# Reordering of the two-sequence software pipeline (router, gate exponential, context, scan, top-two) and a staged wait on the expert-weight staging area

A Trainium2 kernel in raw Bass, reviewed for correctness before it was run.

## The reference

~~~python
import numpy as np
import jax
import jax.numpy as jnp
def _softmax(x, axis=-1):
    return jax.nn.softmax(x, axis=axis)
def _gelu(x):
    return jax.nn.gelu(x, approximate=True)
def _silu(x):
    return jax.nn.silu(x)
def _sigmoid(x):
    return jax.nn.sigmoid(x)
def _layernorm(x, axis=-1, eps=1e-05):
    m = jnp.mean(x, axis=axis, keepdims=True)
    v = jnp.var(x, axis=axis, keepdims=True)
    return (x - m) / jnp.sqrt(v + eps)
def _scatter_add(tgt, idx, src, axis=0):
    return tgt.at[idx].add(src)
def _segment_sum(src, seg, n):
    return jax.ops.segment_sum(src, seg, n)
kernel_name = 'mk_lm_tower_d2_tok_ids256_r4_55a10f'
def setup_inputs(seed: int=0):
    np.random.seed(seed)
    _w = jnp.asarray
    def _rec_inputs():
        import jax
        import jax.numpy as jnp
        _rk = jax.random.key(seed)
        x = jax.random.randint(jax.random.fold_in(_rk, 1), (8, 1024), 0, 262137, jnp.int32)
        return x
    x = _rec_inputs()
    def _L0_tok_setup():
        import jax, jax.numpy as jnp
        import numpy as np
        NUM_EMB1 = 128
        NUM_EMB2 = 128
        EMB_DIM = 64
        BATCH, SEQ = (16, 1024)
        key = jax.random.key(seed)
        k1, k2, k3, k4, k5 = jax.random.split(key, 5)
        x = jax.random.randint(k1, (BATCH, SEQ), 0, NUM_EMB1 * NUM_EMB2, dtype=jnp.int64 if jax.config.jax_enable_x64 else jnp.int32)
        emb1 = jax.random.normal(k2, (NUM_EMB1, EMB_DIM), dtype=jnp.float32)
        emb2 = jax.random.normal(k3, (NUM_EMB2, EMB_DIM), dtype=jnp.float32)
        lim = 1.0 / np.sqrt(2 * EMB_DIM)
        W = jax.random.uniform(k4, (EMB_DIM, 2 * EMB_DIM), minval=-lim, maxval=lim, dtype=jnp.float32)
        b = jax.random.uniform(k5, (EMB_DIM,), minval=-lim, maxval=lim, dtype=jnp.float32)
        return {'x': x, 'emb1': emb1, 'emb2': emb2, 'W': W, 'b': b}
    _L0_tok_all = _L0_tok_setup()
    _L0_tok_in = {k: v for k, v in _L0_tok_all.items() if k in ('emb1', 'emb2', 'W', 'b')}
    del _L0_tok_all
    def _L0_attn_setup():
        import jax, jax.numpy as jnp
        import numpy as np
        key = jax.random.key(seed)
        inputs = jax.random.normal(key, (8, 512, 64), dtype=jnp.float32)
        return {'inputs': inputs}
    _L0_attn_all = _L0_attn_setup()
    _L0_attn_in = {k: v for k, v in _L0_attn_all.items() if k in ()}
    del _L0_attn_all
    def _L0_ffn_setup():
        import jax, jax.numpy as jnp
        import numpy as np
        C = 64
        HID = 256
        E = 8
        TEMP = 1.0
        key = jax.random.key(seed)
        ks = jax.random.split(key, 7)
        x = jax.random.normal(ks[0], (8, 4096, C), dtype=jnp.float32)
        W1 = jax.random.normal(ks[1], (C, HID), dtype=jnp.float32) * 0.02
        b1 = jnp.zeros((HID,), dtype=jnp.float32)
        Wg = jax.random.normal(ks[2], (HID, E), dtype=jnp.float32) * 0.02
        bg = jnp.zeros((E,), dtype=jnp.float32)
        Wd = jax.random.normal(ks[3], (E, HID, C), dtype=jnp.float32) * 0.02
        bd = jnp.zeros((E, C), dtype=jnp.float32)
        return {'x': x, 'W1': W1, 'b1': b1, 'Wg': Wg, 'bg': bg, 'Wd': Wd, 'bd': bd}
    _L0_ffn_all = _L0_ffn_setup()
    _L0_ffn_in = {k: v for k, v in _L0_ffn_all.items() if k in ('W1', 'b1', 'Wg', 'bg', 'Wd', 'bd')}
    del _L0_ffn_all
    def _L1_attn_setup():
        import jax, jax.numpy as jnp
        import numpy as np
        D_MODEL = 64
        EXPAND = 2
        D_STATE = 8
        E = D_MODEL * EXPAND
        BATCH = 8
        SEQ = 512
        BN_EPS = 1e-05
        key = jax.random.key(seed)
        ks = jax.random.split(key, 8)
        x = jax.random.normal(ks[0], (BATCH, SEQ, D_MODEL), jnp.float32)
        w1 = jax.random.normal(ks[1], (E, D_MODEL), jnp.float32) * 0.05
        b1 = jnp.zeros((E,), jnp.float32)
        wd = jax.random.normal(ks[2], (E, 1, 5), jnp.float32) * 0.1
        bd = jnp.zeros((E,), jnp.float32)
        gamma = jnp.ones((E,), jnp.float32)
        beta = jnp.zeros((E,), jnp.float32)
        rmean = jnp.zeros((E,), jnp.float32)
        rvar = jnp.ones((E,), jnp.float32)
        A = -jnp.ones((E,), jnp.float32) * 0.5
        Bm = jax.random.normal(ks[3], (E, D_STATE), jnp.float32) * 0.1
        Cm = jax.random.normal(ks[4], (E, D_STATE), jnp.float32) * 0.1
        Dv = jax.random.normal(ks[5], (E,), jnp.float32) * 0.1
        w2 = jax.random.normal(ks[6], (D_MODEL, E), jnp.float32) * 0.05
        b2 = jnp.zeros((D_MODEL,), jnp.float32)
        return dict(x=x, w1=w1, b1=b1, wd=wd, bd=bd, gamma=gamma, beta=beta, rmean=rmean, rvar=rvar, A=A, Bm=Bm, Cm=Cm, Dv=Dv, w2=w2, b2=b2)
    _L1_attn_all = _L1_attn_setup()
    _L1_attn_in = {k: v for k, v in _L1_attn_all.items() if k in ('w1', 'b1', 'wd', 'bd', 'gamma', 'beta', 'rmean', 'rvar', 'A', 'Bm', 'Cm', 'Dv', 'w2', 'b2')}
    del _L1_attn_all
    def _L1_ffn_setup():
        import jax, jax.numpy as jnp
        import numpy as np
        D_IN, D_HID, D_OUT = (64, 128, 64)
        N_EXPERTS, TOP_K = (64, 2)
        B, S = (8, 1024)
        key = jax.random.key(seed)
        ks = jax.random.split(key, 8)
        scale_in = 1.0 / np.sqrt(D_IN)
        scale_hid = 1.0 / np.sqrt(D_HID)
        return {'x': jax.random.normal(ks[0], (B, S, D_IN), dtype=jnp.float32), 'Wr': jax.random.uniform(ks[1], (D_IN, N_EXPERTS), jnp.float32, -scale_in, scale_in), 'br': jax.random.uniform(ks[2], (N_EXPERTS,), jnp.float32, -scale_in, scale_in), 'W1': jax.random.uniform(ks[3], (N_EXPERTS, D_IN, D_HID), jnp.float32, -scale_in, scale_in), 'b1': jax.random.uniform(ks[4], (N_EXPERTS, D_HID), jnp.float32, -scale_in, scale_in), 'W2': jax.random.uniform(ks[5], (N_EXPERTS, D_HID, D_OUT), jnp.float32, -scale_hid, scale_hid), 'b2': jax.random.uniform(ks[6], (N_EXPERTS, D_OUT), jnp.float32, -scale_hid, scale_hid)}
    _L1_ffn_all = _L1_ffn_setup()
    _L1_ffn_in = {k: v for k, v in _L1_ffn_all.items() if k in ('Wr', 'br', 'W1', 'b1', 'W2', 'b2')}
    del _L1_ffn_all
    return {'x': x, 'L0_tok_emb1': _L0_tok_in['emb1'], 'L0_tok_emb2': _L0_tok_in['emb2'], 'L0_tok_W': _L0_tok_in['W'], 'L0_tok_b': _L0_tok_in['b'], 'L0_ffn_W1': _L0_ffn_in['W1'], 'L0_ffn_b1': _L0_ffn_in['b1'], 'L0_ffn_Wg': _L0_ffn_in['Wg'], 'L0_ffn_bg': _L0_ffn_in['bg'], 'L0_ffn_Wd': _L0_ffn_in['Wd'], 'L0_ffn_bd': _L0_ffn_in['bd'], 'L1_attn_w1': _L1_attn_in['w1'], 'L1_attn_b1': _L1_attn_in['b1'], 'L1_attn_wd': _L1_attn_in['wd'], 'L1_attn_bd': _L1_attn_in['bd'], 'L1_attn_gamma': _L1_attn_in['gamma'], 'L1_attn_beta': _L1_attn_in['beta'], 'L1_attn_rmean': _L1_attn_in['rmean'], 'L1_attn_rvar': _L1_attn_in['rvar'], 'L1_attn_A': _L1_attn_in['A'], 'L1_attn_Bm': _L1_attn_in['Bm'], 'L1_attn_Cm': _L1_attn_in['Cm'], 'L1_attn_Dv': _L1_attn_in['Dv'], 'L1_attn_w2': _L1_attn_in['w2'], 'L1_attn_b2': _L1_attn_in['b2'], 'L1_ffn_Wr': _L1_ffn_in['Wr'], 'L1_ffn_br': _L1_ffn_in['br'], 'L1_ffn_W1': _L1_ffn_in['W1'], 'L1_ffn_b1': _L1_ffn_in['b1'], 'L1_ffn_W2': _L1_ffn_in['W2'], 'L1_ffn_b2': _L1_ffn_in['b2']}
def reference(x, L0_tok_emb1, L0_tok_emb2, L0_tok_W, L0_tok_b, L0_ffn_W1, L0_ffn_b1, L0_ffn_Wg, L0_ffn_bg, L0_ffn_Wd, L0_ffn_bd, L1_attn_w1, L1_attn_b1, L1_attn_wd, L1_attn_bd, L1_attn_gamma, L1_attn_beta, L1_attn_rmean, L1_attn_rvar, L1_attn_A, L1_attn_Bm, L1_attn_Cm, L1_attn_Dv, L1_attn_w2, L1_attn_b2, L1_ffn_Wr, L1_ffn_br, L1_ffn_W1, L1_ffn_b1, L1_ffn_W2, L1_ffn_b2):
    import jax
    import jax.numpy as jnp
    def _L0_tok_ref(x, emb1, emb2, W, b):
        import jax, jax.numpy as jnp
        import numpy as np
        NUM_EMB1 = 128
        NUM_EMB2 = 128
        EMB_DIM = 64
        BATCH, SEQ = (16, 1024)
        dim2 = NUM_EMB2
        x1 = emb1[x // dim2]
        x2 = emb2[x % dim2]
        h = jnp.concatenate([x1, x2], axis=-1)
        y = jnp.tanh(jnp.einsum('bsk,dk->bsd', h, W) + b)
        return y
    def _L0_attn_ref(inputs):
        import jax, jax.numpy as jnp
        import numpy as np
        d_k = jnp.asarray(inputs.shape[-1], dtype=inputs.dtype)
        scores = jnp.einsum('bnd,bmd->bnm', inputs, inputs) / jnp.sqrt(d_k)
        weights = jax.nn.softmax(scores, axis=-1)
        context = jnp.einsum('bnm,bmd->bnd', weights, inputs)
        return context
    def _L0_ffn_ref(x, W1, b1, Wg, bg, Wd, bd):
        import jax, jax.numpy as jnp
        import numpy as np
        C = 64
        HID = 256
        E = 8
        TEMP = 1.0
        orig_shape = x.shape
        xf = x.reshape(-1, orig_shape[-1])
        H = jax.nn.gelu(xf @ W1 + b1, approximate=False)
        probs = jax.nn.softmax((H @ Wg + bg) / TEMP, axis=-1)
        assign = jnp.argmax(probs, axis=-1)
        out = jnp.zeros_like(xf)
        for e in range(Wd.shape[0]):
            y = H @ Wd[e] + bd[e]
            sel = (assign == e)[:, None]
            out = out + jnp.where(sel, probs[:, e:e + 1] * y, 0.0)
        return out.reshape(orig_shape)
    def _L1_attn_ref(x, w1, b1, wd, bd, gamma, beta, rmean, rvar, A, Bm, Cm, Dv, w2, b2):
        import jax, jax.numpy as jnp
        import numpy as np
        D_MODEL = 64
        EXPAND = 2
        D_STATE = 8
        E = D_MODEL * EXPAND
        BATCH = 8
        SEQ = 512
        BN_EPS = 1e-05
        xc = jax.nn.silu(jnp.einsum('bld,ed->ble', x, w1) + b1)
        xcc = jnp.transpose(xc, (0, 2, 1))
        y = jax.lax.conv_general_dilated(xcc, wd, window_strides=(1,), padding=[(2, 2)], dimension_numbers=('NCH', 'OIH', 'NCH'), feature_group_count=E)
        y = y + bd[None, :, None]
        scale = gamma * jax.lax.rsqrt(rvar + BN_EPS)
        y = y * scale[None, :, None] + (beta - rmean * scale)[None, :, None]
        y = jax.nn.silu(y)
        x_local = jnp.transpose(y, (0, 2, 1))
        expA = jnp.exp(A)
        def step(h, xt):
            h = expA[None, :, None] * h + xt[:, :, None] * Bm[None]
            yt = jnp.einsum('bes,es->be', h, Cm) + Dv * xt
            return (h, yt)
        h0 = jnp.zeros((x.shape[0], E, D_STATE), x.dtype)
        _, ys = jax.lax.scan(step, h0, jnp.transpose(x_local, (1, 0, 2)))
        out = jnp.transpose(ys, (1, 0, 2))
        out = jnp.einsum('ble,de->bld', out, w2) + b2
        return out
    def _L1_ffn_ref(x, Wr, br, W1, b1, W2, b2):
        import jax, jax.numpy as jnp
        import numpy as np
        D_IN, D_HID, D_OUT = (64, 128, 64)
        N_EXPERTS, TOP_K = (64, 2)
        B, S = (8, 1024)
        Bx, Sx, D = x.shape
        xf = x.reshape(-1, D)
        T = xf.shape[0]
        E = Wr.shape[1]
        logits = xf @ Wr + br
        topk_logits, topk_idx = jax.lax.top_k(logits, TOP_K)
        gates = jax.nn.softmax(topk_logits, axis=1)
        combine = jnp.zeros((T, E), xf.dtype).at[jnp.arange(T)[:, None], topk_idx].add(gates)
        out = jnp.zeros((T, W2.shape[-1]), xf.dtype)
        for e in range(E):
            h = jax.nn.relu(xf @ W1[e] + b1[e])
            y = h @ W2[e] + b2[e]
            out = out + combine[:, e:e + 1] * y
        return out.reshape(Bx, Sx, -1)
    h = _L0_tok_ref(x, L0_tok_emb1, L0_tok_emb2, L0_tok_W, L0_tok_b)
    h = h + _L0_attn_ref(_layernorm(h, axis=-1))
    h = h + _L0_ffn_ref(_layernorm(h, axis=-1), L0_ffn_W1, L0_ffn_b1, L0_ffn_Wg, L0_ffn_bg, L0_ffn_Wd, L0_ffn_bd)
    h = h + _L1_attn_ref(_layernorm(h, axis=-1), L1_attn_w1, L1_attn_b1, L1_attn_wd, L1_attn_bd, L1_attn_gamma, L1_attn_beta, L1_attn_rmean, L1_attn_rvar, L1_attn_A, L1_attn_Bm, L1_attn_Cm, L1_attn_Dv, L1_attn_w2, L1_attn_b2)
    h = h + _L1_ffn_ref(_layernorm(h, axis=-1), L1_ffn_Wr, L1_ffn_br, L1_ffn_W1, L1_ffn_b1, L1_ffn_W2, L1_ffn_b2)
    return h
_drawn_inputs = setup_inputs
def setup_inputs(seed=0):
    import zlib
    import numpy as np
    out = dict(_drawn_inputs(seed))
    spreads = {'L0_ffn_b1': (0.0, 0.8),
     'L0_ffn_bg': (0.0, 0.366),
     'L0_ffn_bd': (0.0, 0.489),
     'L1_attn_b1': (0.0, 0.8),
     'L1_attn_bd': (0.0, 0.8),
     'L1_attn_gamma': (1.0, 0.6),
     'L1_attn_beta': (0.0, 0.8),
     'L1_attn_rmean': (0.0, 0.8),
     'L1_attn_rvar': (1.0, 0.6),
     'L1_attn_A': (-0.5, 0.6),
     'L1_attn_b2': (0.0, 2.0)}
    factors = {'L0_ffn_W1': 8.0,
     'L0_ffn_Wg': 8.0,
     'L0_ffn_Wd': 6.794,
     'L1_attn_w1': 8.0,
     'L1_attn_wd': 8.0,
     'L1_attn_Bm': 6.777,
     'L1_attn_Cm': 8.0,
     'L1_attn_Dv': 5.28,
     'L1_attn_w2': 4.825,
     'L1_ffn_b1': 25.2,
     'L1_ffn_Wr': 8.0,
     'L1_ffn_br': 8.0,
     'L1_ffn_W1': 8.0,
     'L1_ffn_W2': 8.0,
     'L1_ffn_b2': 64.0}
    for name, (base, spread) in spreads.items():
        noise = np.random.default_rng([zlib.crc32(name.encode()), seed]).standard_normal(out[name].shape)
        drawn = base * np.exp(spread * noise) if base else spread * noise
        out[name] = jnp.asarray(drawn.astype(out[name].dtype))
    for name, factor in factors.items():
        out[name] = (out[name] * factor).astype(out[name].dtype)
    return out
~~~

## The kernel before

This version passed the check below.

Parts that the change does not touch are left out, as marked.

~~~python
from contextlib import ExitStack
import concourse.bass as bass
from concourse import mybir
ALU = mybir.AluOpType
ACT = mybir.ActivationFunctionType
AX = mybir.AxisListType.X
F32 = mybir.dt.float32
BF16 = mybir.dt.bfloat16
F16 = mybir.dt.float16
I32 = mybir.dt.int32
U32 = mybir.dt.uint32
P = 128
D = 64
SEQS, SEQ = 8, 1024
T = SEQ // P
HALVES = 2
TH = SEQS * T // HALVES
VOCAB = 128
HID = 256
CH = HID // P
E8 = 8
TAPS = 5
STATE = 8
EX = 64
HID2 = 128
TOP = 2
LN_EPS = 1e-5
BN_EPS = 1e-5
BLOCKS = TH * P * TOP // P + EX
GROUP = 4
GROUPS = BLOCKS // GROUP
SLOTS = BLOCKS * P
W65 = D + 1
PARTS = 3
EX_BITS = 6
STAGE_E = 16
RSQRT_SEED = 0x5F3759DF
def lm_tower(nc, a, out):
    ctx = ExitStack()
    with ctx:
        def sb(name, shape, dt=F32):
            return ctx.enter_context(nc.sbuf_tensor(name, shape, dt))
        def sem(name):
            return ctx.enter_context(nc.semaphore(name))
        idx_dram = nc.dram_tensor("idx_dram", [2, SEQS * SEQ], BF16)
        xs_dram = [nc.dram_tensor(f"xs_dram{h}", [SLOTS, 2 * D], F16) for h in range(HALVES)]
        ys_dram = [nc.dram_tensor(f"ys_dram{h}", [SLOTS, D], F32) for h in range(HALVES)]
        table_parts = sb("table_parts", [VOCAB, 3, 2, D], BF16)
        ffn_w1 = sb("ffn_w1", [P, PARTS, HID], BF16)
        ffn_b1 = sb("ffn_b1", [P, CH])
        ffn_wg = sb("ffn_wg", [P, CH, E8])
        ffn_bg = sb("ffn_bg", [P, E8])
        ffn_wd = sb("ffn_wd", [P, CH, E8, D])
        ffn_bd = sb("ffn_bd", [T * E8, T, D])
        ssm_w1t = sb("ssm_w1t", [P, PARTS, P], BF16)
        ssm_col = sb("ssm_col", [P, 8])
        ssm_taps = sb("ssm_taps", [P, TAPS])
# ... lines 58 to 61 left out
        ssm_b2 = sb("ssm_b2", [P, D])
        moe_wr = sb("moe_wr", [P, PARTS, EX], BF16)
        moe_br = sb("moe_br", [P, EX])
        moe_w1 = sb("moe_w1", [P, PARTS, EX, HID2], BF16)
        moe_b1 = sb("moe_b1", [HID2, EX])
        moe_w2 = sb("moe_w2", [HID2, EX, D])
        ident = sb("ident", [P, P])
        ident16 = sb("ident16", [P, P], F16)
        before = sb("before", [P, P], BF16)
        ones = sb("ones", [P, P], BF16)
        iota_p = sb("iota_p", [P, 1])
# ... lines 73 to 124 left out
        moe_b1r = ering[0:EX, 3, 0:HID2]
        moe_w1f = h_all[:, TH:, :].rearrange("p t d -> p (t d)")[:, 0:STAGE_E * HID2]
        yconv = [ht[:, s, 0, :] for s in range(2)]
        ysilu = [ht[:, s, 1, :] for s in range(2)]
# ... lines 129 to 151 left out
        wide = [ctx.enter_context(nc.psum_tensor(f"wide{i}", [P, 512], F32)) for i in range(4)]
        trp = [ctx.enter_context(nc.psum_tensor(f"trp{i}", [P, 512], F32)) for i in range(2)]
        outp = [ctx.enter_context(nc.psum_tensor(f"outp{i}", [P, 512], F32)) for i in range(2)]
# ... lines 155 to 174 left out
        LN = ("attention", "experts8", "ssm", "router")
# ... lines 176 to 198 left out
        yb_mm, yb_ready = sem("yb_mm"), sem("yb_ready")
        w1_loaded, w1_split, b2_loaded, split_step = sem("w1_loaded"), sem("w1_split"), sem("b2_loaded"), sem("split_step")
        out_ready, out_stored = sem("out_ready"), sem("out_stored")
        N_SETUP_LOADS = 27
        TURNED = (3, 1, 1, 1)
        SJ = 2 * T
        LAST = SEQS - 1
        UNIT_LOOPS = SEQS // 2 - 1
# ... lines 207 to 210 left out
        class Group:
# ... lines 212 to 219 left out
            def tiles(self):
                return slice(self.n * T, (self.n + 1) * T) if self.i is None else bass.ds(self.i * (2 * T) + self.n * T, T)
            def before(self):
                return Group(self.i, self.n - 1)
            def after(self):
# ... lines 225 to 229 left out
        SSM_AT = 7
        ZEROS = SLOTS * D // P // (TH * D)
# ... lines 232 to 256 left out
        def _(sp):
# ... lines 258 to 297 left out
            sp.dma_start(moe_w2[:, :, :], a["L1_ffn_W2"].rearrange("e k n -> k e n")).then_inc(moe_loaded, 16)
            for c in range(EX // STAGE_E):
                if c:
                    sp.wait_ge(w1_split, c)
                w = a["L1_ffn_W1"][c * STAGE_E:(c + 1) * STAGE_E].rearrange("e k n -> k e n")
                for k in range(2):
                    sp.dma_start(moe_w1f[k * D:(k + 1) * D, :].rearrange("p (e n) -> p e n", n=HID2), w).then_inc(w1_loaded, 16)
# ... lines 305 to 310 left out
            for half in range(HALVES):
# ... lines 312 to 317 left out
                def load(i, u):
                    sp.dma_start(xb[:, u, :, :].rearrange("p j d -> p (j d)"),
                                 src[bass.ds(2 * i + u, 1)].rearrange("a p n -> p (a n)")).then_inc(xb_loaded[u], 16)
                def store(i, u, back=0):
                    sp.wait_ge(yb_ready, 2 * i + (half * GROUPS + u + 3 - 2 * back))
                    sp.dma_start(dst[bass.ds(2 * i + (u - 2 * back), 1)].rearrange("a p n -> p (a n)"),
                                 yb[:, u, :, :].rearrange("p j d -> p (j d)")).then_inc(yb_stored[u], 16)
                for u in range(2):
# ... lines 326 to 331 left out
                with sp.Fori(1, n - 1) as i:
                    for u in range(2):
                        sp.wait_ge(xbt_mm, 2 * i + (half * GROUPS + u + 1))
                        load(i + 1, u)
                        store(i, u, back=1)
                for i in (n - 2, n - 1):
                    for u in range(2):
# ... lines 339 to 346 left out
        def _(pool):
            pool.memset(ident[:, :], 0.0).then_inc(consts, 1)
            pool.memset(before[:, :], 1.0).then_inc(consts, 1)
            pool.memset(ones[:, :], 1.0).then_inc(consts, 1)
            pool.wait_ge(consts, 3)
            pool.affine_select(out=ident[:, :], in_=ident[:, :], compare_op=ALU.not_equal, fill=1.0,
                               base=0, pattern=[[-1, P]], channel_multiplier=1).then_inc(consts, 1)
            pool.affine_select(out=before[:, :], in_=before[:, :], compare_op=ALU.is_gt, fill=0.0,
                               base=0, pattern=[[1, P]], channel_multiplier=-1).then_inc(consts, 1)
            pool.iota(iota_p[:, :], [[0, 1]], base=0, channel_multiplier=1,
# ... lines 357 to 365 left out
            at = 0
            for c in range(EX // STAGE_E):
                pool.wait_ge(w1_loaded, 32 * (c + 1))
                for part in range(PARTS):
                    dst = moe_w1[:, part, c * STAGE_E:(c + 1) * STAGE_E, :].rearrange("p e n -> p (e n)")
                    pool.tensor_copy(dst, moe_w1f).then_inc(split_step, 1)
                    at += 1
                    pool.wait_ge(split_step, at)
                    if part < PARTS - 1:
                        pool.tensor_tensor(moe_w1f, moe_w1f, dst, ALU.subtract).then_inc(split_step, 1)
                        at += 1
                        pool.wait_ge(split_step, at)
                pool.sem_inc(w1_split, 1)
            for half in range(HALVES):
                pool.wait_ge(rows_ready, half + 1)
# ... lines 381 to 401 left out
        def _(act):
# ... lines 403 to 422 left out
                        act.wait_ge(pv_done, q.count(SJ, i - 3))
                    act.activation(ering[:, i % 4, :], wide[i % 4][:, :], ACT.Exp, scale=D ** -0.5).then_inc(exp_done, 1)
            def gelu(q):
                for c in range(CH):
                    for g in range(2):
                        b = c * 2 + g
                        act.wait_ge(h_ready, q.count(4, b + 1))
                        act.activation(ht[:, parity(q), c, g * 512:(g + 1) * 512], wide[b][:, :], ACT.Gelu,
                                       bias=ffn_b1[:, c:c + 1]).then_inc(gelu_done, 1)
            def gate_exp(q):
                s = parity(q)
                act.wait_ge(fd_ready, q + 1)
                act.activation(fe[s][:, :, :], fd[s][:, :, :], ACT.Exp).then_inc(fexp_done, 1)
            def selection(q):
                s = parity(q)
                act.wait_ge(selt_mm, q + 1)
                act.activation(selt[s][:, :], outp[s][0:T * E8, 64:64 + P], ACT.Copy).then_inc(selt_done, 1)
            def silu1(q):
                for g in range(2):
                    act.wait_ge(u_ready, q.count(2, g + 1))
                    act.activation(up[:, parity(q), pad + g * 512:pad + (g + 1) * 512], trp[g][:, :], ACT.Silu,
                                   bias=ssm_col[:, 0:1]).then_inc(silu1_done, 1)
            def silu2(q):
                s = parity(q)
                act.wait_ge(conv_done, q + 1)
                act.activation(ysilu[s], yconv[s], ACT.Silu, bias=ssm_bn[:, 1:2], scale=ssm_bn[:, 0:1]).then_inc(silu2_done, 1)
            def save_rows(q):
                act.activation(xn_all[:, q.tiles(), :], xs[parity(q)][:, :, 1:3, :].rearrange("p t k d -> p t (k d)"),
                               ACT.Copy).then_inc(xn_saved, 1)
            def unit(q, front=True, back=True, pre=True):
                prev = q.before()
                if front:
                    evacuate(q, 0)
                    exponentials(q, 0, SSM_AT + 3, earlier=back)
                if back:
                    evacuate(prev, 2)
                    silu1(prev)
                if front:
                    exponentials(q, SSM_AT + 3, 2 * T, earlier=back)
                if back:
                    silu2(prev)
                if front:
                    evacuate(q, 1)
                    gelu(q)
                    gate_exp(q)
                if back:
                    evacuate(prev, 3)
                    save_rows(prev)
                if pre:
                    tanh(q.after())
                if front:
                    selection(q)
            def route(half):
                for k in range(4):
                    act.wait_ge(cnt_mm, 4 * half + k + 1)
                    bank = (trp + outp)[k]
                    act.activation(cnt[:, 16 * k:16 * (k + 1), 1:TH + 1],
                                   bank[:, :].rearrange("p (e t) -> p e t", t=TH), ACT.Copy).then_inc(cnt_ready, 1)
                act.wait_ge(gdiff_ready, half + 1)
                act.activation(gates[:, half * TH:(half + 1) * TH, 2], gates[:, half * TH:(half + 1) * TH, 2],
                               ACT.Exp).then_inc(gexp_done, 1)
            act.wait_ge(setup_done, 1)
            act.wait_ge(bd_loaded, 16 * (2 * CH + T))
            tanh(Group(None, 0))
            unit(Group(None, 0), back=False)
            act.wait_ge(zero_stored, 16 * HALVES * ZEROS)
            with act.Fori(0, UNIT_LOOPS) as i:
                unit(Group(i, 1))
                unit(Group(i, 2))
            route(0)
            unit(Group(None, LAST), pre=False)
            unit(Group(None, SEQS), front=False, pre=False)
            route(1)
            for half in range(HALVES):
                def turned(g):
                    u = parity(g)
                    act.wait_ge(xbt_mm, g + (half * GROUPS + 1))
                    act.activation(xbt[:, u, :], trp[u][:, 0:GROUP * P // 2].bitcast(F16), ACT.Copy).then_inc(xbt_ready, 1)
                def hidden(g):
                    u = parity(g)
                    _, es = experts(act, half, g)
                    act.wait_ge(hb_mm, g + (half * GROUPS + 1))
                    for j, e in enumerate(es):
                        last = act.activation(hbt[:, u, j * P:(j + 1) * P], wide[u][:, j * P:(j + 1) * P], ACT.Relu,
                                              bias=moe_b1[:, bass.ds(e, 1)])
                    last.then_inc(hb_ready, 1)
                pipeline(act, turned, hidden)
        @block.tensor
        def _(pe):
            pe.wait_ge(consts, 9)
            pe.wait_ge(w_loaded, 16 * N_SETUP_LOADS)
            pe.transpose(trp[0][:, 0:P], emb[:, :], ident[:, :]).then_inc(setup_t, 1)
            pe.transpose(trp[0][:, P:P + D], tok_w[:, :], ident[0:D, 0:D]).then_inc(setup_t, 1)
# ... lines 516 to 525 left out
            pe.wait_ge(bd_loaded, 16 * (2 * CH + T))
            def transposes(q, stage, after_ssm=True):
                pe.wait_ge(xn_ready[stage], q + 1)
                if stage == 1 and after_ssm:
                    pe.wait_ge(silu1_done, q.count(2, 0))
                for k in range(TURNED[stage]):
# ... lines 532 to 541 left out
            def by_parts(out_, weights, moving, weights_move=False):
                for part in range(PARTS):
                    w = weights(part)
                    last = pe.matmul(out_, moving if weights_move else w, w if weights_move else moving,
                                     start=(part == 0), stop=(part == PARTS - 1))
                return last
            def embedding(q):
                s = parity(q)
                pe.wait_ge(hot_ready, q + 1)
                for t in range(T):
                    for k in range(2):
                        for part in range(3):
                            last = pe.matmul(outp[s][:, t * D:(t + 1) * D], hot[s][:, k, t * P:(t + 1) * P],
                                             table_parts[:, part, k, :], start=(k + part == 0), stop=(k + part == 3))
                last.then_inc(tok_mm, 1)
            def scores(q, i, earlier):
                s = parity(q)
                if i >= 4:
                    pe.wait_ge(exp_done, q.count(SJ, i - 3))
                elif earlier:
                    pe.wait_ge(d_done, q.count(T, i - 3))
                m, g = i % T, i // T
                pe.matmul(wide[i % 4][:, :], xt[s][:, m * P:(m + 1) * P], xt_high[s][:, g * 512:(g + 1) * 512],
                          start=True, stop=False)
                pe.matmul(wide[i % 4][:, :], xt[s][:, m * P:(m + 1) * P], xt_low[s][:, g * 512:(g + 1) * 512],
                          start=False, stop=True).then_inc(s_ready, 1)
            def weighted(q, i):
                s = parity(q)
                m, g = i % T, i // T
                pe.wait_ge(exp_done, q.count(SJ, i + 1))
                if m == 0 and g == 1:
                    pe.wait_ge(ctx_done, q.count(2, 1))
                for n in range(4):
                    last = pe.matmul(outp[s][:, n * W65:(n + 1) * W65], ering[:, i % 4, n * P:(n + 1) * P],
                                     xn[s][:, m, :], start=(m == 0 and n == 0), stop=(m == T - 1),
                                     skip_group_check=True)
                last.then_inc(pv_done, 1)
            def attention(q, earlier, beside):
                lag = 2
                for i in range(SJ + lag):
                    if i < SJ:
                        scores(q, i, earlier)
                    if i >= lag:
                        weighted(q, i - lag)
                        beside(i - lag)
            def hidden_layer(q, after_ssm):
                s = parity(q)
                transposes(q, 1, after_ssm)
                xt_there(q, 1)
                for c in range(CH):
                    for g in range(2):
                        by_parts(wide[c * 2 + g][:, :], lambda part: ffn_w1[:, part, c * P:(c + 1) * P],
                                 xt[s][:, g * 512:(g + 1) * 512]).then_inc(h_ready, 1)
                pe.wait_ge(gelu_done, q.count(4, 4))
                for t in range(T):
                    for c in range(CH):
                        last = pe.matmul(outp[s][:, t * E8:(t + 1) * E8], ht[:, s, c, t * P:(t + 1) * P],
                                         ffn_wg[:, c, :], start=(c == 0), stop=(c == CH - 1), skip_group_check=True)
                    if t == T - 1:
                        last.then_inc(flog_ready, 1)
                    if t % 2 == 1:
                        expert_layer(q, [t // 2])
            def expert_layer(q, tiles):
                for t in tiles:
                    if t >= 4:
                        pe.wait_ge(d_done, q.count(T, t - 3))
                    for c in range(CH):
                        last = pe.matmul(wide[t % 4][:, :], ht[:, parity(q), c, t * P:(t + 1) * P],
                                         ffn_wd[:, c, :, :].rearrange("p e d -> p (e d)"), start=(c == 0), stop=(c == CH - 1))
                    last.then_inc(d_ready, 1)
            def selection_turned(q):
                s = parity(q)
                pe.wait_ge(selp_ready, q + 1)
                alone(pe)
                pe.transpose(outp[s][0:T * E8, 64:64 + P], selp[s][:, :, :].rearrange("p t e -> p (t e)"), ident[:, :]).then_inc(selt_mm, 1)
            def expert_biases(q):
                s = parity(q)
                pe.wait_ge(selt_done, q + 1)
                pe.matmul(outp[s][:, :], selt[s][:, :], ffn_bd[:, :, :].rearrange("p t d -> p (t d)"),
                          start=True, stop=True).then_inc(bd_ready, 1)
            def ssm_in(q):
                transposes(q, 2)
                xt_there(q, 2)
                for g in range(2):
                    by_parts(trp[g][:, :], lambda part: ssm_w1t[:, part, :],
                             xt[parity(q)][:, g * 512:(g + 1) * 512]).then_inc(u_ready, 1)
            def ssm_out(q):
                s = parity(q)
                pe.wait_ge(scan_done, q + 1)
                for t in range(T):
                    pe.matmul(outp[s][:, t * D:(t + 1) * D], gst[:, s, t * P:(t + 1) * P], ssm_w2bc[:, :],
                              start=True, stop=False)
                    last = pe.matmul(outp[s][:, t * D:(t + 1) * D], ysilu[s][:, t * P:(t + 1) * P], ssm_w2d[:, :],
                                     start=False, stop=True)
                last.then_inc(mout_ready, 1)
            def router(q):
                s = parity(q)
                transposes(q, 3)
                xt_there(q, 3)
                for t in range(T):
                    last = by_parts(outp[s][:, t * EX:(t + 1) * EX], lambda part: moe_wr[:, part, :],
                                    xt[s][:, t * P:(t + 1) * P], weights_move=True)
                last.then_inc(rlog_ready, 1)
            def unit(q, front=True, back=True, pre=True):
                prev = q.before()
                if front:
                    transposes(q, 0)
                    xt_there(q, 0)
                    attention(q, back, lambda i: ssm_in(prev) if back and i == SSM_AT else None)
                elif back:
                    ssm_in(prev)
                if back:
                    ssm_out(prev)
                if front:
                    hidden_layer(q, back)
                if back:
                    router(prev)
                if pre:
                    if back:
                        pe.wait_ge(logits_read, prev + 1)
                    embedding(q.after())
                if front:
                    expert_layer(q, range(4, T))
                    selection_turned(q)
                    expert_biases(q)
            def route(half):
                pe.wait_ge(picks_ready, half + 1)
                for k in range(4):
                    pe.matmul((trp + outp)[k][:, :], ones[:, :],
                              picks[:, :, 16 * k:16 * (k + 1)].rearrange("p t e -> p e t"),
                              start=True, stop=True).then_inc(cnt_mm, 1)
                for k in range(4):
                    pe.matmul(wide[k][:, :], before[:, :], picks[:, 8 * k:8 * (k + 1), :].rearrange("p t e -> p (t e)"),
                              start=True, stop=True).then_inc(place_mm, 1)
                pe.wait_ge(eb_ready, half + 1)
                pe.matmul(outp[0][0:1, 0:BLOCKS], eb[:, :], ident[:, 0:BLOCKS], start=True, stop=True).then_inc(expert_mm, 1)
            embedding(Group(None, 0))
            unit(Group(None, 0), back=False)
            with pe.Fori(0, UNIT_LOOPS) as i:
                unit(Group(i, 1))
                unit(Group(i, 2))
            route(0)
            pe.wait_ge(expert_ready, 1)
            unit(Group(None, LAST), pre=False)
            unit(Group(None, SEQS), front=False, pre=False)
            route(1)
            pe.wait_ge(expert_ready, HALVES)
            pe.wait_ge(moe_loaded, 16)
            pe.wait_ge(w1_split, EX // STAGE_E)
            even_group = pe.alloc_register("even_group")
            odd_group = [None]
            for half in range(HALVES):
                before_ = half * GROUPS
                def turn(g):
                    u = parity(g)
                    if g.i is None:
                        pe.wait_ge(xb_loaded[u], 16 * (before_ // 2 + g.n // 2 + 1))
                    else:
                        pe.wait_ge(xb_loaded[u], 16 * g.i + 16 * (before_ // 2 + g.n // 2 + 1))
                    alone(pe)
# ... lines 702 to 728 left out
        def _(dve):
# ... lines 730 to 779 left out
            for src, parts in ((ffn_w1f, ffn_w1), (ssm_w1f, ssm_w1t), (moe_wrf, moe_wr)):
                for part in range(PARTS):
                    step(dve.tensor_copy(parts[:, part, :], src))
                    if part < PARTS - 1:
                        step(dve.tensor_tensor(src, src, parts[:, part, :], ALU.subtract))
            dve.wait_ge(decay_ready, 1)
# ... lines 786 to 789 left out
            SH = [P, T, D]
# ... lines 791 to 804 left out
            def split(stage, s):
# ... lines 806 to 810 left out
                dve.sem_inc(xn_ready[stage], 1)
            def context(q, g):
                s = parity(q)
                dve.wait_ge(pv_done, q.count(SJ, (g + 1) * T))
# ... lines 815 to 819 left out
            G = [P, T, E8]
            def expert_gate(q):
                s = parity(q)
                dve.wait_ge(flog_ready, q + 1)
                lo = outp[s][:, 0:T * E8].rearrange("p (t e) -> p t e", e=E8)
                step(dve.tensor_tensor(gate[:, 0, :, :], lo, bc(ffn_bg[:, :].unsqueeze(1), G), ALU.add))
                step(dve.tensor_reduce(gate1[:, 0, :], gate[:, 0, :, :], AX, ALU.max))
                step(dve.tensor_tensor(fd[s][:, :, :], gate[:, 0, :, :], bc(gate1[:, 0, :].unsqueeze(2), G), ALU.subtract))
                dve.sem_inc(fd_ready, 1)
                step(dve.tensor_scalar(gate[:, 1, :, :], fd[s][:, :, :], 0.0, None, ALU.is_equal))
                step(dve.tensor_tensor(gate[:, 1, :, :], gate[:, 1, :, :], bc(rank_e8[:, :].unsqueeze(1), G), ALU.mult))
                step(dve.tensor_reduce(gate1[:, 1, :], gate[:, 1, :, :], AX, ALU.max))
                step(dve.tensor_tensor(gate[:, 2, :, :], gate[:, 1, :, :], bc(gate1[:, 1, :].unsqueeze(2), G), ALU.is_equal))
                dve.wait_ge(fexp_done, q + 1)
                step(dve.tensor_reduce(gate1[:, 2, :], fe[s][:, :, :], AX, ALU.add))
                step(dve.reciprocal(gate1[:, 3, :], gate1[:, 2, :]))
                step(dve.tensor_tensor(selp[s][:, :, :], gate[:, 2, :, :], bc(gate1[:, 3, :].unsqueeze(2), G), ALU.mult))
                dve.sem_inc(selp_ready, 1)
            def select(q, tiles):
                s = parity(q)
                for t in tiles:
                    dve.wait_ge(d_ready, q.count(T, t + 1))
                    step(dve.tensor_tensor(dtmp[s][:, t % 2, :, :], wide[t % 4][:, :].rearrange("p (e d) -> p e d", d=D),
                                           bc(selp[s][:, t, :].unsqueeze(2), [P, E8, D]), ALU.mult))
                    dve.sem_inc(d_done, 1)
                    step(dve.tensor_reduce(acc[:, t, :], dtmp[s][:, t % 2, :, :].rearrange("p e d -> p d e"), AX, ALU.add))
            def add_experts(q):
                s = parity(q)
                step(dve.tensor_tensor(h[s][:, :, :], h[s][:, :, :], acc[:, :, :], ALU.add))
                dve.wait_ge(bd_ready, q + 1)
                step(dve.tensor_tensor(h[s][:, :, :], outp[s][:, :].rearrange("p (t d) -> p t d", d=D), h[s][:, :, :], ALU.add))
            def convolution(q):
                s = parity(q)
                dve.wait_ge(silu1_done, q.count(2, 2))
                step(dve.tensor_scalar(yconv[s], up[:, s, 0:SEQ], ssm_taps[:, 0:1], None, ALU.mult))
                for k in range(1, TAPS):
                    step(dve.scalar_tensor_tensor(yconv[s], up[:, s, k:k + SEQ], ssm_taps[:, k:k + 1], yconv[s], ALU.mult, ALU.add))
                dve.sem_inc(conv_done, 1)
            def scan(q):
                s = parity(q)
                dve.wait_ge(silu2_done, q + 1)
                step(dve.tensor_tensor_scan(gst[:, s, 0:SEQ], bc(ssm_bn[:, 2:3], [P, SEQ]), ysilu[s], 0.0, ALU.mult, ALU.add))
                dve.sem_inc(scan_done, 1)
            def add_ssm(q):
                s = parity(q)
                dve.wait_ge(mout_ready, q + 1)
                if q.i is not None:
                    dve.wait_ge(w1_split, EX // STAGE_E)
                step(dve.tensor_tensor(h[s][:, :, :], outp[s][:, :].rearrange("p (t d) -> p t d", d=D), h[s][:, :, :], ALU.add))
                step(dve.tensor_tensor(h_all[:, q.tiles(), :], h[s][:, :, :], bc(ssm_b2[:, :].unsqueeze(1), SH), ALU.add))
                layernorm(h_all[:, q.tiles(), :], s)
                split(3, s)
            def top_two(q):
                s = parity(q)
                dve.wait_ge(rlog_ready, q + 1)
                step(dve.tensor_tensor(lg[s][:, :, :], outp[s][:, :].rearrange("p (t e) -> p t e", e=EX),
                                       bc(moe_br[:, :].unsqueeze(1), [P, T, EX]), ALU.add))
                dve.sem_inc(logits_read, 1)
                alone(dve)
                for t in range(T):
                    last = dve.max(v8[s][:, t, :], lg[s][:, t, :])
                step(last)
                alone(dve)
                for t in range(T):
                    last = dve.max_index(i8[s][:, t, :], v8[s][:, t, :], lg[s][:, t, :])
                step(last)
                step(dve.tensor_copy(top_val[:, q.tiles(), :], v8[s][:, :, 0:TOP]))
                step(dve.tensor_copy(top_idx[:, q.tiles(), :], i8[s][:, :, 0:TOP]))
            def one_hot(q):
                s = parity(q)
                dve.wait_ge(idx_loaded[s], q.of_parity() * 16)
                step(dve.tensor_scalar(hot[s][:, :, :], idx_row[:, :, s * SEQ:(s + 1) * SEQ], iota_p[:, 0:1], None, ALU.is_equal))
                dve.sem_inc(hot_ready, 1)
            def first_rows(q):
                s = parity(q)
                dve.wait_ge(tanh_done, q + 1)
                layernorm(h[s][:, :, :], s)
                split(0, s)
            def unit(q, front=True, back=True, pre=True):
                prev, s = q.before(), parity(q)
                if back:
                    layernorm(h[1 - s][:, :, :], 1 - s)
                    split(2, 1 - s)
                if front:
                    context(q, 0)
                if back:
                    convolution(prev)
                    scan(prev)
                if front:
                    context(q, 1)
                    layernorm(h[s][:, :, :], s)
                    split(1, s)
                if back:
                    add_ssm(prev)
                if pre:
                    one_hot(q.after())
                if front:
                    expert_gate(q)
                    select(q, range(2))
                if back:
                    top_two(prev)
                if front:
                    select(q, range(2, 4))
                if pre:
                    first_rows(q.after())
                if front:
                    select(q, range(4, T))
                    add_experts(q)
            def route(half):
                tiles = slice(half * TH, (half + 1) * TH)
                OH = [P, TH, EX]
                for k in range(TOP):
                    step(dve.tensor_tensor(pick[k], bc(iota_e[:, :].unsqueeze(1), OH),
                                           bc(top_idx[:, tiles, k].unsqueeze(2), OH), ALU.is_equal))
                step(dve.tensor_tensor(picks, pick[0], pick[1], ALU.add))
                dve.sem_inc(picks_ready, 1)
                step(dve.tensor_tensor(gates[:, tiles, 2], top_val[:, tiles, 1], top_val[:, tiles, 0], ALU.subtract))
                dve.sem_inc(gdiff_ready, 1)
                step(dve.memset(seg_keep[:, :, :], 1.0))
                step(dve.memset(seg_keep[:, :, 0:1], 0.0))
                step(dve.memset(cnt[:, :, 0:1], 0.0))
                dve.wait_ge(cnt_ready, 4 * (half + 1))
                step(dve.tensor_tensor_scan(cum[:, :, :].rearrange("p e t -> p (e t)"), seg_keep[:, :, :].rearrange("p e t -> p (e t)"),
                                            cnt[:, :, :].rearrange("p e t -> p (e t)"), 0.0, ALU.mult, ALU.add))
                step(dve.tensor_scalar(nb_i[:, :], cum[:, :, TH], float(P - 1), None, ALU.add))
                step(dve.tensor_scalar(nb_i[:, :], nb_i[:, :], 7, None, ALU.arith_shift_right))
                step(dve.tensor_copy(nb[:, 0, :], nb_i[:, :]))
                step(dve.tensor_tensor_scan(nb[:, 1, :], bc(seg_keep[:, 0, 1:2], [P, EX]), nb[:, 0, :], 0.0, ALU.mult, ALU.add))
                step(dve.tensor_tensor(nb[:, 2, :], nb[:, 1, :], nb[:, 0, :], ALU.subtract))
                step(dve.tensor_scalar(nb[:, 4, :], nb[:, 2, :], iota_p[:, 0:1], None, ALU.is_le))
                step(dve.tensor_reduce(eb[:, :], nb[:, 4, :], AX, ALU.add))
                dve.sem_inc(eb_ready, 1)
                step(dve.tensor_scalar(nb[:, 3, :], nb[:, 2, :], float(P), None, ALU.mult))
                for k in range(4):
                    dve.wait_ge(place_mm, 4 * half + k + 1)
                    step(dve.tensor_tensor(place[:, 8 * k:8 * (k + 1), :], wide[k][:, :].rearrange("p (t e) -> p t e", e=EX),
                                           cum[:, :, 8 * k:8 * (k + 1)].rearrange("p e t -> p t e"), ALU.add))
                step(dve.tensor_tensor(place, place, bc(nb[:, 3, :].unsqueeze(1), OH), ALU.add))
                for k in range(TOP):
                    step(dve.tensor_tensor(prod, place, pick[k], ALU.mult))
                    step(dve.tensor_reduce(slot_f[:, k, :], prod, AX, ALU.add))
                step(dve.tensor_copy(slot_i[:, 0, :, :], slot_f[:, :, :]))
                step(dve.tensor_scalar(slot_i[:, 1, :, :], slot_i[:, 0, :, :], ~(GROUP * P - 1), None, ALU.bitwise_and))
                step(dve.tensor_scalar(slot_i[:, 2, :, :], slot_i[:, 0, :, :], P - 1, 2, ALU.bitwise_and, ALU.logical_shift_left))
                step(dve.tensor_scalar(slot_i[:, 3, :, :], slot_i[:, 0, :, :], 7, GROUP - 1, ALU.logical_shift_right, ALU.bitwise_and))
                step(dve.tensor_tensor(slot_i[:, 1, :, :], slot_i[:, 1, :, :], slot_i[:, 2, :, :], ALU.bitwise_or))
                step(dve.tensor_tensor(rows[half][:, :, :], slot_i[:, 1, :, :], slot_i[:, 3, :, :], ALU.bitwise_or))
# ... lines 967 to 983 left out
            first_rows(Group(None, 0))
            unit(Group(None, 0), back=False)
            def two_units(i):
                unit(Group(i, 1))
# ... lines 988 to 993 left out
            unit(Group(None, LAST), pre=False)
            unit(Group(None, SEQS), front=False, pre=False)
            route(1)
            for u in range(2):
# ... lines 998 to 1020 left out
DVE_MAIN = 252
def kernel(**inputs):
# ... lines 1023 to 1028 left out
    for name, v in inputs.items():
        v = _np.ascontiguousarray(v)
        arrays[f"in_{name}"] = v
        handles[name] = nc.dram_tensor(f"in_{name}", v.shape, _mybir.dt.from_np(v.dtype), kind="ExternalInput").ap()
    result = nc.dram_tensor("out_0", (SEQS, SEQ, D), F32, kind="ExternalOutput").ap()
# ... lines 1034 to 1037 left out
~~~

## The change

The change shortens stalls in the per-sequence pipeline of the tower. The router of the previous sequence now runs on the tensor engine between the gate-logit matmuls of the current one. The scalar and vector engines take up the matching work in that order: evacuation and row saving before the gate exponential, and `top_two` before `expert_gate`. The second attention context also moves ahead of the scan, and the vector engine waits for a share of the expert-weight split that grows with its loop trip.

~~~diff
--- before.py
+++ after.py
@@ -463,12 +463,13 @@
                     silu2(prev)
                 if front:
                     evacuate(q, 1)
                     gelu(q)
-                    gate_exp(q)
                 if back:
                     evacuate(prev, 3)
                     save_rows(prev)
+                if front:
+                    gate_exp(q)
                 if pre:
                     tanh(q.after())
                 if front:
                     selection(q)
@@ -583,11 +584,11 @@
                         scores(q, i, earlier)
                     if i >= lag:
                         weighted(q, i - lag)
                         beside(i - lag)
-            def hidden_layer(q, after_ssm):
-                s = parity(q)
-                transposes(q, 1, after_ssm)
+            def hidden_layer(q, back):
+                s = parity(q)
+                transposes(q, 1, back)
                 xt_there(q, 1)
                 for c in range(CH):
                     for g in range(2):
                         by_parts(wide[c * 2 + g][:, :], lambda part: ffn_w1[:, part, c * P:(c + 1) * P],
@@ -600,8 +601,10 @@
                     if t == T - 1:
                         last.then_inc(flog_ready, 1)
                     if t % 2 == 1:
                         expert_layer(q, [t // 2])
+                    if t == 3 and back:
+                        router(q.before())
             def expert_layer(q, tiles):
                 for t in tiles:
                     if t >= 4:
                         pe.wait_ge(d_done, q.count(T, t - 3))
@@ -653,9 +656,9 @@
                 if back:
                     ssm_out(prev)
                 if front:
                     hidden_layer(q, back)
-                if back:
+                elif back:
                     router(prev)
                 if pre:
                     if back:
                         pe.wait_ge(logits_read, prev + 1)
@@ -863,9 +866,10 @@
             def add_ssm(q):
                 s = parity(q)
                 dve.wait_ge(mout_ready, q + 1)
                 if q.i is not None:
-                    dve.wait_ge(w1_split, EX // STAGE_E)
+                    done = EX // STAGE_E * (2 * PARTS - 1)
+                    dve.wait_ge(split_step, q.i * (done // 2 - 1) + (done - 2 * (done // 2 - 1)))
                 step(dve.tensor_tensor(h[s][:, :, :], outp[s][:, :].rearrange("p (t d) -> p t d", d=D), h[s][:, :, :], ALU.add))
                 step(dve.tensor_tensor(h_all[:, q.tiles(), :], h[s][:, :, :], bc(ssm_b2[:, :].unsqueeze(1), SH), ALU.add))
                 layernorm(h_all[:, q.tiles(), :], s)
                 split(3, s)
@@ -903,24 +907,24 @@
                 if front:
                     context(q, 0)
                 if back:
                     convolution(prev)
+                if front:
+                    context(q, 1)
+                if back:
                     scan(prev)
                 if front:
-                    context(q, 1)
                     layernorm(h[s][:, :, :], s)
                     split(1, s)
                 if back:
                     add_ssm(prev)
                 if pre:
                     one_hot(q.after())
-                if front:
-                    expert_gate(q)
-                    select(q, range(2))
                 if back:
                     top_two(prev)
                 if front:
-                    select(q, range(2, 4))
+                    expert_gate(q)
+                    select(q, range(4))
                 if pre:
                     first_rows(q.after())
                 if front:
                     select(q, range(4, T))
~~~

## The check

The check is the build for the chip, then a run in the instruction-level simulator with its race detector on. The run must end, and the outputs must be finite and agree with the reference within bounds. The ways it can end:

A. it passes
B. a data race: two accesses to the same memory (SBUF, PSUM or DRAM) that nothing orders, a PSUM bank conflict among them
C. a semaphore race: a wait that different increments can meet, or an increment or clear that is not ordered with a wait and can change what the wait sees
D. deadlock or hang: instructions wait on each other for ever, whether the build finds the cycle, the simulator stops, or the run times out
E. NaN or inf turns up in an output or on the way
F. wrong values: finite, but they differ from the reference by more than the check allows
G. a read of memory that was never written or still holds another tile's data, or an access out of bounds
H. the build refuses the kernel: no space, an operand or instruction that the hardware rules do not allow, or a check of the builder such as low-precision accumulation
I. the chip stops the program with an error

## The review, before the run

**The staged wait in `add_ssm` (least trusted).** `moe_w1f` is `h_all[:, TH:, :]`, so Pool's weight split and the vector engine's `h_all` writes share bytes.
- `done = 4 * 5 = 20`. Pool increments `split_step` five times per chunk (three copies, two subtractions) over four chunks, which gives 20.
- The wait is `q.i * 9 + 2`, that is 2, 11 and 20 for trips 0, 1 and 2.
- `q` is `prev`. Trip 0 writes tiles 0–15, trip 1 writes 16–31 and trip 2 writes 32–47. `TH` is 32, so only trip 2 enters the staging half, and it waits for the 20th increment, which is the last read of `moe_w1f`.
- Sequences 6 and 7 have `q.i is None` and come later in vector program order.
- `at = 0` and a Pool wait after each step make the increments totally ordered, so no wait can be met by a different increment.
- SP fills a chunk only after `w1_split`, and Pool waits for `w1_loaded`, so no load is outstanding at 20.
- The tensor engine keeps its own `w1_split` wait before the experts.
- Register-valued waits already exist (`16 * g.i + ...`). Only the factor 9 is new among the lines shown.

**Deadlock, steady unit, by engine.**
- Vector: `context(q, 1)` now precedes `scan(prev)` and needs all 16 `pv_done`. Attention needs `ctx_done` from `context(q, 0)`, the exponentials, and `ssm_in(prev)`, whose `xn_ready[2]` comes earlier. None of these needs the scan.
- `silu2(prev)` needs `conv_done`, still issued before `context(q, 1)`. `ssm_out` waits on `scan_done` only after attention has ended.
- Tensor: the router after `t == 3` needs `xn_ready[3]` from `add_ssm(prev)`. That needs `mout_ready`, already issued, and Pool. It does not need `flog_ready`.
- Scalar: `evacuate(prev, 3)` follows `gelu(q)`, whose four increments the tensor engine has already awaited. With `gate_exp` left in front this would be a cycle through `fd_ready`, `rlog_ready` and `xt_there`. The move removes it.
- `top_two` gets `rlog_ready`; the tensor engine then finishes t = 4..7 and gives `flog_ready`; `expert_gate`, `gate_exp` and `fexp_done` follow.
- `embedding(q.after())` needs `logits_read` and `hot_ready`, both issued earlier by the vector engine. `expert_layer(4..7)` needs `d_done` 1..4 from `select(q, range(4))`, which waits only on `d_ready` 1..4 from inside `hidden_layer`.
- Edge units: with `back=False` no router is issued. With `front=False`, `elif back` issues it once. The last full unit issues it inside `hidden_layer`. No router is lost or doubled.

**PSUM.**
- The router writes `outp[parity(prev)]` and the logits write `outp[parity(q)]`, which are different banks. Each logit group has `stop` at `c == 1` before the router starts.
- `add_ssm` has read the router's bank before `xn_ready[3]`, and `embedding` overwrites it only after `logits_read`.
- Transposes and evacuations keep the order 0(q), 2(prev), 1(q), 3(prev) on both engines, so `trp` counts hold. `silu1_done` still guards stage 1.
- `context(q, 1)` has read `outp[s]` before `xn_ready[1]`, so before the first logit.
- `wide[2]` and `wide[3]` are free after `gelu_done`.

**SBUF reuse.**
- `save_rows(prev)` reads `xs[1-s]`. `first_rows` rewrites it only after `tanh_done`, and `tanh` still follows `save_rows`.
- The router reads `xt[1-s]` and the hidden layer reads `xt[s]`.
- `silu2(prev)` may now overlap `context(q, 1)`. It touches `ht` of the other parity, and the context code touches `outp[s]`.
- `acc`, `dtmp`, `gate` and `lg` are used under these names only by the vector engine, and its operations on them go through `step`, in `top_two` with one `step` for the last of each run of `max` or `max_index`.
- `fe` and `fd` are ordered by `fd_ready` and `fexp_done`.

**Counts, numerics and what stays unseen.** The number of `step` calls is unchanged, so a step total such as `DVE_MAIN` should still hold. The arithmetic of every stage is unchanged. What stays open is hidden aliasing, the bodies of `transposes` and `evacuate`, and register lowering of the new wait.

Chances: A 0.87, B 0.04, C 0.02, D 0.03, E 0.005, F 0.01, G 0.005, H 0.015, I 0.005.

Forecast: A

## The result

The version passed the check.

## Which parts matter

Each of these was run through the same check:

- the change without its part at lines 467 to 467 (from `gate_exp(q)`) of the kernel before: failed with a data race ("RaceCondition: Single-core race (core 0) / WRITE(fe0) without proper synchronization with prior op WRITE(fe0) which is Activation instruction #31, but this WRITE is only synchronized with Activation instructions through #30. / Prior Instruction I-1196 : ACT Activation wait:S[fd_ready]>=1 out=[dt.float32@fe0_set:[[64, 128], [1, 64]]] in=[dt.float32@fd0_set:[[64, 128], [1, 64]], 0, 1, 0] func=ActivationFunctionType.Exp  update:S[fexp_done]++1")
- the change without its part at lines 657 to 867 (from `if back:`) of the kernel before: failed with a data race ("PsumBankConflict: PSUM bank conflict (core 0): PE WRITE(outp0) and the earlier DVE READ(outp0) both use PSUM bank 6, partitions 0-31, and nothing orders them: the earlier instruction is DVE instruction #217 and engine PE is only synchronized with DVE instructions through #215. Two engines may not access one 2048-byte PSUM bank within the same 32-partition quadrant at the same time, reads included and whether or not their bytes overlap (here partitions 0-127 on DVE and 0-127 on PE): the bank is one single-ported RAM per partition and the hardware does not")

## Why

The version passed, so every wait was met and the race detector reported no unordered access in that run. What follows is why, place by place.

**The router, issued once and in the right place.** In a unit with both halves, the tensor engine now issues `router(q.before())` inside `hidden_layer` after `t == 3`, and `elif back:` keeps the later call for the closing unit only. The logits go to `outp[parity(prev)]`. The write follows `xn_ready[3]`, which the vector engine raises at the end of `add_ssm(prev)`, after that function has read the same bank. Where the unit has `pre`, the next writer of the bank, `embedding(q.after())`, stands behind `pe.wait_ge(logits_read, prev + 1)`.

The second left-out run shows how narrow this is. That part restored `if back:`, so the router ran inside `hidden_layer` and again after it. The tool reported a PE write of `outp0` against an earlier DVE read of `outp0`, with PE synchronized only through DVE #215 and the read at #217.

The shown code fits one reading. The repeated router has no wait on `logits_read`, and the read is that of `top_two`, which follows the raising of `xn_ready[3]`. Embedding is the wrong suspect, because it has the wait. The instruction numbers were not counted out.

**The gate exponential, moved and not copied.** The first left-out run kept the old `gate_exp(q)` beside the new one. The report names `fd_ready>=1`, which by `q + 1` is group 0. That unit has `back=False`, so the two calls stand next to each other. The second call's wait on `fd_ready` is already met, and nothing orders its write of `fe0` after the first write.

A second call would also raise `fexp_done` twice per group and let later waits pass early. That was not reached.

The run does not test `gate_exp` in the old place alone. By reading, that would be a cycle. In code order:
- Scalar has `gate_exp(q)` before `evacuate(prev, 3)`.
- Tensor has `router(prev)` before the increment of `flog_ready`.
- Vector has `top_two(prev)` before `expert_gate(q)`.

Scalar would wait for `fd_ready` from vector, vector for `rlog_ready` from tensor, and tensor for the evacuation from scalar, taking `xt_there` (its body is left out) as that wait. Not run.

**The staged wait.** `moe_w1f` takes `STAGE_E * HID2` = 2048 elements, the whole second half of `h_all` (32 tiles of 64). Pool makes five increments per chunk, 20 in all, each awaited through `at`. The wait is `9 * q.i + 2`, so 2, 11 and 20. Trips 0 and 1 write tiles 0–31, outside the staging half. Trip 2 writes tiles 32–47 and waits for the 20th increment, the last copy out of `moe_w1f`. A top value of 19 would leave that copy unordered with the write of `h_all`. Not run.

**The vector order.** `context(q, 1)` before `scan(prev)` holds because attention needs nothing from the scan, and `ssm_out` waits on `scan_done` after attention. `select(q, range(4))` still raises the four `d_done` that `expert_layer(q, range(4, T))` waits for, and itself waits only on `d_ready` from `hidden_layer`.

**What is not settled.** The second left-out part also restored the old `w1_split` wait, so no run isolates the staged wait. The vector reorder has no run of its own. Whether the unit became faster is not shown.

## On a chip

Nothing shown is a chip run. The PSUM page of the Trainium skill says that the hardware does not arbitrate a bank conflict but reports an error and returns wrong data; by the code, the shared `outp` banks rest on semaphores and not on timing, so that order should carry over. The skill's ScalarE page gives measured errors of the `Exp` table, and how these affect results on the chip is not shown here.

## The review in hindsight

The forecast was right. The deciding steps were the wait values 2, 11 and 20 set against the tiles each trip writes, and the walk through all engines for the router's new place.

The line "No router is lost or doubled" is the condition that the second left-out run broke. The remark that `embedding` overwrites the bank "only after `logits_read`" names the guard that a repeated router lacks.

The statement that `gate_exp` left in front would be a cycle is still a reading. The left-out run had the call twice and stopped earlier, on a write of `fe0`. One small gap is that the review counted router calls per kind of unit but made no such count for `gate_exp`. "`fe` and `fd` are ordered by `fd_ready` and `fexp_done`" holds only with one call per unit, which the diff keeps.

## What to carry to other kernels

When a stage is moved inside a software pipeline, count its calls in every kind of unit: first, steady, last and drain. A stage left in both places can find its input waits already met; both left-out runs had such a repeated stage and failed with a race. When a wait is loosened to a value that grows with the trip, work out the value for each trip, and set it against the bytes that trip writes and the last access of the other user.
